# A change to a kernel

A Trainium2 kernel in raw Bass. Each change is traced through the code before it is run; then its result is given, and at the end why.

## The inputs

From the reference program:

~~~python
kernel_name = 'mk_metaformer_d2_conv_nhwc1024_r4_0cff22'
~~~

The reference program's inputs, by name, type and shape:

~~~text
x: float32 [4, 24, 16, 256]
L0_conv_W_qkv: float32 [256, 768]
L0_conv_W_proj: float32 [256, 256]
L0_conv_b_proj: float32 [256]
L0_ffn_gate_w: float32 [256, 8]
L0_ffn_gate_b: float32 [8]
L0_ffn_w1: float32 [8, 256, 1024]
L0_ffn_b1: float32 [8, 1024]
L0_ffn_w2: float32 [8, 1024, 256]
L0_ffn_b2: float32 [8, 256]
L1_conv_W_qkv: float32 [256, 768]
L1_conv_W_proj: float32 [256, 256]
L1_conv_b_proj: float32 [256]
L1_ffn_router_w: float32 [256, 8]
L1_ffn_W1: float32 [8, 256, 1344]
L1_ffn_b1: float32 [8, 1344]
L1_ffn_W2: float32 [8, 672, 256]
L1_ffn_b2: float32 [8, 256]
~~~

## The kernel

This version passes the check below. Parts that the changes do not touch are left out, as marked.

~~~python
from contextlib import ExitStack
import concourse.bass as bass
from concourse import mybir
F32 = mybir.dt.float32
F32R = mybir.dt.float32r
BF16 = mybir.dt.bfloat16
F16 = mybir.dt.float16
I32 = mybir.dt.int32
ALU = mybir.AluOpType
ACT = mybir.ActivationFunctionType
AX = mybir.AxisListType
P = 128
B, N, PIX, C = 4, 24, 16, 256
BN = B * N
TOKENS = B * N * PIX
TILES = TOKENS // P
KC = C // P
HEADS, HD = 16, 16
HPH = P // HD
GROUP = 4
HGROUPS = HEADS // GROUP
NPT = P // PIX
E, TOPK = 8, 2
PAIRS = TILES * TOPK
ACT_TILES = 8
MAX_BLOCKS = (TOKENS * TOPK + E * (P - 1)) // P
MIN_BLOCKS = TOKENS * TOPK // P
TABLE = MAX_BLOCKS + 3
TAB = MAX_BLOCKS + MAX_BLOCKS % 2
ROW_CHUNKS = 4
BUSY_LOAD, BUSY_TOP, BUSY_LIST, BUSY_GATHER, BUSY_LAYER, BUSY_LAST, BUSY_CHUNK = 18, 28, 16, 12, 4, 4, 5
XT_BANKS = (2, 3, 7, 0, 1, 4)
# ... lines 33 to 35 left out
SEED_ROWS = 4
V_BANKS = (6, 7, 4)
FOLD_MM, FOLD = 3, 7
# ... lines 39 to 44 stand in the diff
        self.kt = full + int(tail > 0)
        self.hidden = full * P + tail
        self.tiles = (slice(0, first_tiles), slice(first_tiles, self.kt))
        self.seed_wide = wide + (0 if tail else C)
FFN = [Ffn(wide=1024, full=8, tail=0, first_tiles=4, chunk=512), Ffn(wide=1344, full=5, tail=32, first_tiles=2, chunk=336)]
STACK_LOW, STACK_BIAS_LOW, STACK_ROWS = 64, 96, 98
WORDS = [KC * f.wide + f.kt * C for f in FFN]
SLOT_WORDS = max(WORDS)
SEED_WIDE = max(f.seed_wide for f in FFN)
LN_EPS = (1e-6, 1e-5)
class LayerSems:
    def __init__(self, sem, L):
# ... lines 57 to 59 left out
        self.std = sem(f"std_{L}")
        self.rstd = sem(f"rstd_{L}")
# ... lines 62 to 83 left out
        self.xn2 = sem(f"xn2_{L}")
        self.lg = sem(f"lg_{L}")
# ... lines 86 to 92 stand in the diff
        self.tab = sem(f"tab_{L}")
        self.seeded = sem(f"seeded_{L}")
# ... lines 95 to 121 left out
def metaformer(nc, x, conv_w, ffn_w, out):
    with ExitStack() as ctx:
        def sb(name, shape, dt=F32):
            return ctx.enter_context(nc.sbuf_tensor(name, shape, dt))
        def sem(name):
            return ctx.enter_context(nc.semaphore(name))
        banks = ctx.enter_context(nc.psum_tensor("banks", [P, 8, 512], F32))
        bank = [banks[:, i, :] for i in range(8)]
        w_hi = sb("w_hi", [P, SLOTS, SLOT_WORDS], F32R)
        w_lo = sb("w_lo", [P, SLOTS, SLOT_WORDS], F32R)
# ... lines 132 to 154 stand in the diff
        gated_bias = sb("gated_bias", [P, C])
        one_rows = sb("one_rows", [P, P])
        wroute = sb("wroute", [P, KC, E])
        broute = sb("broute", [P, E])
# ... lines 159 to 173 left out
        std = sb("std", [P, TILES])
        eps_col = sb("eps_col", [P, 2])
        rstd = sb("rstd", [P, TILES])
        less_mean = sb("less_mean", [P, TILES])
        xn2 = raw[:, 1, 0:TILES * C].rearrange("p (i c) -> p i c", i=TILES)
        logits = sb("logits", [P, TILES, E])
        all_ones = sb("all_ones", [P, P])
        b_col = sb("b_col", [P, KC])
# ... lines 182 to 210 stand in the diff
        tab_pieces = sb("tab_pieces", [1, TABLE], I32)
        tab_blocks = sb("tab_blocks", [1, 1], I32)
        id_sb = sb("id_sb", [P, 2, TAB])
        gather_tab = sb("gather_tab", [P, TABLE], I32)
        scatter_tab = sb("scatter_tab", [P, TABLE], I32)
        gate_tab = sb("gate_tab", [P, TABLE])
        xg = expert_io[:, 0:2 * C]
        y_rows = region_b[:, KC * TOKENS - PAIRS * P // 2:KC * TOKENS - PAIRS * P // 2 + 2 * C]
# ... lines 219 to 222 left out
        gcol = sb("gcol", [P, 1], I32)
        scol = sb("scol", [P, 4], I32)
# ... lines 225 to 227 left out
        other_batch = sb("other_batch", [B, GROUP, BN], BF16)
        after_or_at = sb("after_or_at", [P, P], BF16)
# ... lines 230 to 243 stand in the diff
        x_rows = x.rearrange("b n p c -> (b n p) c")
        out_rows = out.rearrange("b n p c -> (b n p) c")
# ... lines 246 to 255 left out
        x_part = sem("x_part")
        last_hot = sem("last_hot")
        stat = sem("stat")
        dve_chain = sem("dve_chain")
# ... lines 260 to 268 left out
        def wait_xn(eng, s, tiles):
            eng.wait_ge(s.xn, min(tiles, ACT_TILES))
            if tiles > ACT_TILES:
                eng.wait_ge(s.xn_dve, tiles - ACT_TILES)
# ... lines 273 to 277 left out
            return y_rows[:, half * C:(half + 1) * C]
        def y_sb(b):
# ... lines 280 to 289 stand in the diff
            with eng.Fori(begin, MIN_BLOCKS - end_less) as b:
                step(b)
            with eng.Fori(MIN_BLOCKS - end_less, MAX_BLOCKS - end_less) as b:
                with eng.If(b + end_less < blocks):
                    step(b)
                with eng.Else():
                    eng.nop()
        def block_loop(eng, step, lead, tab=None, gates=None):
# ... lines 298 to 302 left out
            if tab is not None:
                eng.wait_ge(tab, 3)
# ... lines 305 to 314 left out
        def for_pieces(eng, pieces, split):
            if pieces is None:
                return
            first, end = pieces
# ... lines 319 to 344 left out
        def _(sp):
            def load_x(L, src):
                v = src.rearrange("(i p) c -> p i c", p=P)
                s = lay[L]
                for done, a, b in zip(x_in, (0, 2, 4, 8), (2, 4, 8, TILES)):
                    sp.dma_start(xres[:, a:b, :], v[:, a:b, :]).then_inc(done, 16)
# ... lines 351 to 410 left out
            for L in range(2):
# ... lines 412 to 433 left out
                if L == 0:
                    load_conv(1)
                    sp.wait_ge(s.lg, 1)
# ... lines 437 to 443 left out
                if L == 0:
                    sp.wait_ge(s.w_lo, PIECES * E)
                    load_expert(1, 0, 0)
                    sp.wait_ge(s.tab, 2)
# ... lines 448 to 452 left out
            sp.wait_ge(lay[1].tab, 2)
# ... lines 454 to 456 left out
        def _(pool):
            cc = [0]
            def made(ins):
                cc[0] += 1
                ins.then_inc(made_seq, 1)
                pool.wait_ge(made_seq, cc[0])
# ... lines 463 to 471 left out
            made(pool.affine_select(out=in_batch[:, :], in_=in_batch[:, :], compare_op=ALU.is_ge, fill=0.0,
                                    base=0, pattern=[[1, BN]], channel_multiplier=-N))
            made(pool.affine_select(out=in_batch[:, :], in_=in_batch[:, :], compare_op=ALU.is_ge, fill=0.0,
                                    base=N - 1, pattern=[[-1, BN]], channel_multiplier=N))
            made(pool.memset(other_batch[:, :, :], 0.0))
            made(pool.affine_select(out=other_batch[:, :, :], in_=other_batch[:, :, :], compare_op=ALU.is_ge, fill=NEG,
                                    base=0, pattern=[[0, GROUP], [1, BN]], channel_multiplier=-N))
            made(pool.affine_select(out=other_batch[:, :, :], in_=other_batch[:, :, :], compare_op=ALU.is_ge, fill=NEG,
                                    base=N - 1, pattern=[[0, GROUP], [-1, BN]], channel_multiplier=N))
            pool.sem_inc(const_done, 1)
            made(pool.memset(after_or_at[:, :], -1.0))
            made(pool.affine_select(out=after_or_at[:, :], in_=after_or_at[:, :], compare_op=ALU.is_ge, fill=0.0,
                                    base=0, pattern=[[-1, P]], channel_multiplier=1))
# ... lines 485 to 502 stand in the diff
                w = WORDS[L] // PIECES
                for q in range(PIECES * SLOTS):
                    e, at = q // PIECES, slice((q % PIECES) * w, (q % PIECES + 1) * w)
                    pool.wait_ge(s.first_hi, q + 1)
                    if q == HELD_SPLIT:
                        pool.wait_ge(x_part, L + 1)
# ... lines 509 to 522 left out
                pool.wait_ge(s.tab, 1)
# ... lines 524 to 534 left out
                def scatter(b, rows, n):
# ... lines 536 to 541 left out
                    pool.indirect_dma_start(out=acc, out_offset=bass.IndirectOffsetOnAxis(ap=scol[:, n:n + 1], axis=0),
                                            in_=rows, in_offset=None, bounds_check=TOKENS - 1,
# ... lines 544 to 553 stand in the diff
                        scatter(b - 1, y_half(1 - half), 1 - half)
                blocks = block_count(pool)
                step(0)
                pool.wait_ge(s.tab, 3)
                step(1, 1)
                with pool.Fori(2, MIN_BLOCKS - 2, 2) as b:
# ... lines 560 to 574 left out
        def _(act):
# ... lines 576 to 583 left out
            for L in range(2):
# ... lines 585 to 587 left out
                def deviations(g, second):
                    act.wait_ge(s.var, TILES * second + 4 * (g + 1))
                    nc.scalar.activation(std[:, 4 * g:4 * g + 4], mean_var[:, 4 * g:4 * g + 4, 1], ACT.Sqrt,
                                         bias=eps_col[:, second:second + 1]).then_inc(s.std, 1)
                def normalise(tiles):
                    act.wait_ge(s.rstd, tiles.start // 4 + 1)
                    for i in tiles:
                        nc.scalar.activation(xn[:, i, :], xres[:, i, :], ACT.Identity,
                                             bias=less_mean[:, i:i + 1], scale=rstd[:, i:i + 1]).then_inc(s.xn, 1)
# ... lines 597 to 661 left out
                for j in range(0, 8, 2):
# ... lines 663 to 666 left out
                                   bank[j % 4][0:BN, :].rearrange("p (h q d) -> p h q d", h=2, q=PIX)
                                   ).then_inc(s.o_act, 1)
# ... lines 669 to 675 stand in the diff
                    nc.scalar.copy(outT[:, j // 4, :, 4 * (j % 4):4 * (j % 4) + 4].rearrange("p n q -> p q n"),
# ... lines 677 to 679 left out
                for g in range(3):
                    deviations(g, 1)
                    if g == 2:
                        act.wait_ge(s.std, 6)
                        nc.scalar.activation(table_out[:, 2 * L + 1:2 * L + 2], std[:, 0:1], ACT.Exp)
                    act.wait_ge(s.rstd, 4 + g)
# ... lines 686 to 701 stand in the diff
                                   ).then_inc(s.bias_hot, 1)
# ... lines 703 to 710 left out
                def seed(b, e, pair):
                    chunks = slice(2 * pair, 2 * pair + 2)
                    act.wait_ge(seed_in, e + (E * L + 1))
                    if after(b, 1):
                        act.wait_ge((s.h, s.silu)[pair] if L else s.h, 2 * b)
# ... lines 716 to 773 left out
        def _(dve):
# ... lines 775 to 779 left out
            for L in range(2):
                s, f = lay[L], FFN[L]
                def chain(ins):
                    nchain[0] += 1
                    ins.then_inc(dve_chain, 1)
                    dve.wait_ge(dve_chain, nchain[0])
                def sums_of(tiles):
                    for i in tiles:
                        nc.vector.bn_stats(stats[:, i, :], xres[:, i, :]).then_inc(stat, 1)
                    nstat[0] += len(tiles)
                def stats_of(tiles):
                    dve.wait_ge(stat, nstat[0])
                    for i in tiles:
                        nc.vector.bn_aggr(mean_var[:, i, :], stats[:, i, :]).then_inc(s.var, 1)
                def reciprocals(g, second):
                    dve.wait_ge(s.std, 3 * second + g + 1)
                    tiles = slice(4 * g, 4 * g + 4)
                    chain(nc.vector.reciprocal(rstd[:, tiles], std[:, tiles]))
                    if 3 * second + g < 5:
                        less_means(g)
                def less_means(g):
                    tiles = slice(4 * g, 4 * g + 4)
                    nc.vector.scalar_tensor_tensor(out=less_mean[:, tiles], in0=mean_var[:, tiles, 0], scalar=-1.0,
                                                   in1=rstd[:, tiles], op0=ALU.mult, op1=ALU.mult).then_inc(s.rstd, 1)
# ... lines 804 to 856 left out
                for k in range(KC):
                    nc.vector.tensor_tensor(qmask[:, HPH * k:HPH * (k + 1), :],
                                            qk[:, 0, k, :].unsqueeze(1).to_broadcast([P, HPH, BN]),
                                            q_mask[:, :].unsqueeze(2).to_broadcast([P, HPH, BN]),
                                            ALU.mult).then_inc(s.qm, 1)
# ... lines 862 to 868 left out
                def sm_back(g):
                    dve.wait_ge(s.expd, g + 1)
                    chain(nc.vector.reciprocal(row_sum[:, heads(g)], row_sum[:, heads(g)]))
                    nc.vector.tensor_tensor(probs[:, heads(g), :], probs[:, heads(g), :],
                                            row_sum[:, heads(g)].unsqueeze(2).to_broadcast([BN, GROUP, BN]),
                                            ALU.mult).then_inc(s.attn, 1)
# ... lines 875 to 888 left out
                nc.vector.tensor_copy(b_logit[:, :], bank[5][:, KC * E:KC * E + E]).then_inc(fold, 1)
                dve.wait_ge(s.v, PIX)
                nc.vector.tensor_copy(v_logits[:, :, :], v_sb[:, :, C:C + E]).then_inc(fold, 1)
                for g in range(3):
                    tiles = slice(4 * g, 4 * g + 4)
                    nc.vector.tensor_tensor(xres[:, tiles, :], xres[:, tiles, :],
                                            bproj[:, :].unsqueeze(1).to_broadcast([P, 4, C]), ALU.add).then_inc(s.b_added, 1)
# ... lines 896 to 907 left out
                dve.wait_ge(s.std, 3)
# ... lines 909 to 911 left out
                def tiles_bc(a):
                    return a.unsqueeze(2).to_broadcast([P, TILES, E])
                def experts_bc(a):
# ... lines 915 to 1008 stand in the diff
                chain(nc.vector.tensor_reduce(blk_e[:, 0, :], blk_cmp[:, :, :], AX.X, ALU.add))
                chain(nc.vector.tensor_scalar(tab_e[:, :], blk_e[:, 0, :], float(E - 1), None, ALU.min))
                nc.vector.tensor_scalar(tab_blocks[:, :], endblk[0:1, E - 1:E], -float(MIN_BLOCKS), None, ALU.add
                                        ).then_inc(s.tab, 1)
                if L == 0:
                    dve.wait_ge(s.exp8, 2)
                    chain(nc.vector.tensor_reduce(small[:, 1, :], prob8[:, :, :], AX.X, ALU.add))
                else:
                    dve.wait_ge(s.exp8, 1)
                    chain(nc.vector.tensor_scalar(small[:, 1, :], small[:, 0, :], 1.0, None, ALU.add))
                chain(nc.vector.reciprocal(gate[:, 0, :], small[:, 1, :]))
                chain(nc.vector.tensor_tensor(gate[:, 1, :], small[:, 0, :], gate[:, 0, :], ALU.mult))
# ... lines 1021 to 1027 stand in the diff
                    dve.wait_ge(s.xT_hi, b + 1)
                    nc.vector.tensor_tensor(xT_lo[:, :, :], bank[7][:, 0:C].rearrange("p (k s) -> p k s", k=KC),
                                            xT_hi[:, :, :].bitcast(F32), ALU.subtract).then_inc(s.xT_lo, 1)
# ... lines 1031 to 1038 left out
                def gate_bias(b):
# ... lines 1040 to 1042 left out
                        dve.wait_ge(s.e_sb, b)
                    nc.vector.tensor_scalar(gated_bias[:, :], seed_row(L, e % SEED_ROWS)[:, f.wide:f.wide + C],
# ... lines 1045 to 1052 stand in the diff
                chain(nc.vector.tensor_scalar(due, tab_e[:, 3:TABLE], float(PIECES), float(PIECES * (SLOTS - 1)),
                                              ALU.mult, ALU.subtract))
                chain(nc.vector.tensor_tensor(due, due, free[:, 0:TABLE - 3], ALU.min))
                chain(nc.vector.tensor_tensor(tab_pieces[:, 0:TABLE - 3], due, done[:, 0:TABLE - 3], ALU.max))
                chain(nc.vector.tensor_scalar(id_sb[:, 1, :], id_sb[:, 0, :], -1.0, float(BIG_ROW), ALU.is_equal, ALU.mult))
                chain(nc.vector.tensor_tensor(scatter_tab[:, 0:TAB], id_sb[:, 0, :], id_sb[:, 1, :], ALU.add))
                def gates():
# ... lines 1060 to 1063 left out
                    nc.vector.tensor_tensor(gate_tab[:, 0:TAB], id_sb[:, 1, :], gatep[:, 2, :], ALU.add
                                            ).then_inc(s.tab, 1)
                    dve.wait_ge(s.tab, 3)
                def last_onehot(b, n):
                    nc.vector.scalar_tensor_tensor(out=last_rel[:, n, :], in0=tile_first[:, :], scalar=-1.0,
                                                   in1=col(id_sb[:, 0, :], b).to_broadcast([P, TILES]),
                                                   op0=ALU.mult, op1=ALU.add).then_inc(last_hot, 1)
                    dve.wait_ge(last_hot, 2 * n + 1)
                    nc.vector.tensor_tensor(last_hots[n], iota[:, :].unsqueeze(1).to_broadcast([P, TILES, P]),
                                            last_rel[:, n, :].unsqueeze(2).to_broadcast([P, TILES, P]),
                                            ALU.is_equal).then_inc(last_hot, 1)
# ... lines 1075 to 1136 left out
        def _(pe):
# ... lines 1138 to 1154 left out
            for L in range(2):
# ... lines 1156 to 1198 left out
                for v in range(2):
                    for m in range(KC):
                        for k in range(KC):
                            o = (KC * v + m) * BN
                            mm = pe.matmul(bank[5][:, o:o + BN], wqkv[:, k, v * C + m * P:v * C + (m + 1) * P],
# ... lines 1204 to 1213 left out
                for kd in range(KC):
                    for k in range(KC):
                        mm = pe.transpose(bank[5][:, (KC * kd + k) * P:(KC * kd + k + 1) * P],
                                          wproj[:, k, kd * P:(kd + 1) * P], ident[:, :])
                mm.then_inc(fold_mm, 1)
# ... lines 1219 to 1225 left out
                for k in range(KC):
                    mm = pe.matmul(bank[5][:, KC * E:KC * E + E], all_ones[:, :], b_route[:, k, :],
                                   start=(k == 0), stop=(k == KC - 1))
                mm.then_inc(fold_mm, 1)
# ... lines 1230 to 1236 left out
                for j in range(8):
# ... lines 1238 to 1240 left out
                    for h in (2 * j, 2 * j + 1):
                        o = (h - 2 * j) * C
                        mm = pe.matmul(bank[j % 4][0:BN, o:o + C], attnT[:, h, :], v_sb[:, :, h * HD:(h + 1) * HD],
                                       start=True, stop=True)
                    mm.then_inc(s.av_mm, 1)
                for j in range(8):
# ... lines 1247 to 1252 left out
                    for q in range(4):
                        mm = pe.transpose(bank[4 + j % 4][:, q * BN:(q + 1) * BN], o_sb[:, q0 + q, k * P:(k + 1) * P],
                                          ident[0:BN, 0:BN])
                    mm.then_inc(s.oT_mm, 1)
# ... lines 1257 to 1259 left out
                for j in range(6):
                    if j >= 4:
                        pe.wait_ge(s.attn, HGROUPS + j - 3)
                    for i in range(2):
                        n = NPT * (2 * j + i)
                        for k in range(KC):
                            mm = pe.matmul(bank[2 * (j % 4) + i][:, 0:C + E], outT[:, k, n:n + NPT, :], wproj[:, k, :],
                                           start=(k == 0), stop=(k == KC - 1))
# ... lines 1268 to 1286 stand in the diff
                    pe.matmul(bank[n][:, :], busy_in[:, :],
                              busy_in[:, :].unsqueeze(1).to_broadcast([P, 512 // P, P]), start=True, stop=True
                              ).then_inc(swept, 1)
                keep_busy(BUSY_GATHER, 7)
                pe.wait_ge(s.tab, 2)
                def x_transpose(b, half):
# ... lines 1293 to 1298 left out
                    for k in range(KC):
                        mm = pe.transpose(bank[7][:, k * P:(k + 1) * P], rows[:, k * P:(k + 1) * P], ident[:, :])
                    mm.then_inc(s.xT_mm, 1)
# ... lines 1302 to 1304 left out
                def first_product(b, e):
# ... lines 1306 to 1309 left out
                    for n, c in enumerate(order):
# ... lines 1311 to 1313 left out
                        for k in range(KC):
                            mm = product(bank[c][:, 0:f.chunk], xT_hi[:, k, :], xT_lo[:, k, :], high[:, k, cs],
                                         low[:, k, cs], False, k == KC - 1, onto=True)
                        mm.then_inc(s.h_mm, 1)
                def h_transpose(b):
                    for j in range(2):
# ... lines 1320 to 1322 left out
                        for k in range(f.tiles[j].start, f.tiles[j].stop):
# ... lines 1324 to 1328 left out
                            mm = pe.transpose(bank[4 + j][0:rows, o:o + P], tile, ident[:, :])
                        mm.then_inc(s.hT_mm, 1)
                def second_product(b, e):
# ... lines 1332 to 1335 left out
                    for k in range(f.full):
# ... lines 1337 to 1339 left out
                        mm = product(bank[6][:, 0:C], hT_hi[:, k, :], hT_lo[:, k, :], high[:, k, :], low[:, k, :],
                                     k == 0, k == f.kt - 1)
                    if f.tail:
                        mm = pe.matmul(bank[6][:, 0:C], hT_hi[0:STACK_ROWS, f.full, :], high[0:STACK_ROWS, f.full, :],
                                       start=False, stop=True)
                    mm.then_inc(s.e_mm, 1)
# ... lines 1346 to 1353 left out
                    first_product(b + 1, e_new)
                blocks = block_count(pe)
# ... lines 1356 to 1366 stand in the diff
                pe.wait_ge(s.tab, 3)
                step(1, 0)
# ... lines 1369 to 1377 left out
                def last_rows(j, n):
                    for i in range(2):
                        mm = pe.matmul(bank[XT_BANKS[j]][:, i * C:(i + 1) * C], last_hots[n][:, 2 * j + i, :], last_y[n],
# ... lines 1381 to 1424 left out
~~~

## The check

Each version is built for the chip and then run in the instruction-level simulator with its race detector on. The run must end, and the outputs must be finite and agree with the reference within bounds. A version can fail by a data race, a semaphore race, a deadlock, NaN or inf, wrong values, a read of memory that it has not written, or a refusal by the build. The simulator fills memory that was never written with NaN and refuses most reads of bytes that still belong to an earlier tile.

## Change 1, to the kernel above

~~~diff
--- before.py
+++ after.py
@@ -39,6 +39,8 @@
 PIECES = 4
 NEG = -1.0e30
 BIG_ROW = 4096
+GROUPS = PAIRS // 2
+TO_BLOCK = 1.5 * 2.0 ** 30
 class Ffn:
     def __init__(self, wide, full, tail, first_tiles, chunk):
         self.wide, self.full, self.tail, self.chunk, self.chunks = wide, full, tail, chunk, wide // chunk
@@ -86,7 +88,7 @@
         self.top2 = sem(f"top2_{L}")
         self.exp8 = sem(f"exp8_{L}")
         self.cnt_mm = sem(f"cnt_mm_{L}")
-        self.blk_hot = sem(f"blk_hot_{L}")
+        self.gates = sem(f"gates_{L}")
         self.hot_rows = sem(f"hot_rows_{L}")
         self.hot_blk = sem(f"hot_blk_{L}")
         self.tab_mm = sem(f"tab_mm_{L}")
@@ -132,23 +134,25 @@
         raw = sb("raw", [P, 2, SLOT_WORDS])
         with nc.sbuf_tensor("seed_rows", [P, SEED_ROWS * SEED_WIDE], F32) as seed_rows:
             pass
-        xres = sb("xres", [P, TILES, C])
-        region_d = sb("region_d", [P, SEED_ROWS * SEED_WIDE - TILES * C])
+        xres_all = sb("xres", [P, TILES, C + E])
+        region_d = sb("region_d", [P, SEED_ROWS * SEED_WIDE - TILES * (C + E)])
+        xres = xres_all[:, :, 0:C]
+        x_logits = xres_all[:, :, C:C + E]
         with nc.sbuf_tensor("region_a", [P, 4096], F32) as region_a:
             pass
-        with nc.sbuf_tensor("onehot_blk", [P, PAIRS, 5, TAB], BF16) as onehot_blk:
+        with nc.sbuf_tensor("onehot_blk", [P, GROUPS, 4, TAB, 2], BF16) as onehot_blk:
             pass
         hT_hi = sb("hT_hi", [P, 8, P], F32R)
         hT_lo = sb("hT_lo", [P, 8, P], F32R)
         xT_hi = sb("xT_hi", [P, KC, P], F32R)
         xT_lo = sb("xT_lo", [P, KC, P], F32R)
         h_sb = sb("h_sb", [P, 1024])
-        blk_hot = sb("blk_hot", [P, PAIRS, TAB], BF16)
+        blk_hot = sb("blk_hot", [P, GROUPS, TAB, 2], BF16)
         region_a_rest = sb("region_a_rest", [P, 4096 - 2 * 1024 - 2 * C - 1024 - PAIRS * TAB // 2])
         with nc.sbuf_tensor("region_b", [P, KC * TOKENS], F32) as region_b:
             pass
         expert_io = sb("expert_io", [P, KC * TOKENS - PAIRS * P // 2])
-        onehot_row = sb("onehot_row", [P, PAIRS, P], BF16)
+        onehot_row = sb("onehot_row", [P, GROUPS, P, 2], BF16)
         wqkv = sb("wqkv", [P, KC, 3 * C + E])
         wproj = sb("wproj", [P, KC, C + E])
         bproj = sb("bproj", [P, C])
@@ -182,29 +186,29 @@
         b_route = sb("b_route", [P, KC, E])
         b_logit = sb("b_logit", [P, E])
         wprojT = sb("wprojT", [P, KC, C])
-        x_logits = sb("x_logits", [P, TILES, E])
         v_logits = sb("v_logits", [BN, PIX, E])
         lg2 = sb("lg2", [P, TILES, E])
         prob8 = sb("prob8", [P, TILES, E])
         past_io = expert_io[:, 2 * C + FFN[1].chunk * 2:]
         cand = past_io[:, 0:TILES * E].rearrange("p (i e) -> p i e", i=TILES)
         m_top = sb("m_top", [P, TOPK, TILES])
-        i_top = sb("i_top", [P, TOPK, TILES])
-        pick = sb("pick", [P, TOPK, E, TILES])
-        picked = sb("picked", [P, E, TILES], BF16)
+        pick = sb("pick", [P, TOPK, TILES, E], BF16)
+        nth = sb("nth", [P, TILES, E])
         gate = sb("gate", [P, TOPK, TILES])
         gate_part = sb("gate_part", [P, 3, TOPK, TILES], BF16)
         small = sb("small", [P, 4, TILES])
         incl = sb("incl", [P, E, TILES])
         place = sb("place", [P, E, TILES])
-        term = past_io[:, TILES * E:3 * TILES * E].rearrange("p (k e i) -> p k e i", k=TOPK, e=E)
-        cnt_i = sb("cnt_i", [P, 2, E], I32)
-        nblk = sb("nblk", [P, E])
+        slot_of = sb("slot_of", [P, TILES, E])
+        term = past_io[:, TILES * E:3 * TILES * E].rearrange("p (k i e) -> p k i e", k=TOPK, e=E)
+        padded = sb("padded", [P, E])
+        slots_of = sb("slots_of", [P, 1 + E])
+        first_slot = sb("first_slot", [P, 1 + E])
         endblk = sb("endblk", [P, E])
-        base = sb("base", [P, E])
-        slot_f = sb("slot_f", [P, TOPK, TILES])
-        slot_i = sb("slot_i", [P, 3, TOPK, TILES], I32)
-        rowblk = sb("rowblk", [P, 2, PAIRS])
+        slot_f = sb("slot_f", [P, PAIRS])
+        blk_slot = sb("blk_slot", [P, PAIRS])
+        less_blk = sb("less_blk", [P, PAIRS], BF16)
+        less_row = sb("less_row", [P, PAIRS], BF16)
         blk_cmp = sb("blk_cmp", [1, TABLE, E])
         blk_e = sb("blk_e", [1, 4, TABLE])
         tab_e = sb("tab_e", [1, TABLE], I32)
@@ -230,14 +234,14 @@
         ones = sb("ones", [P, P], BF16)
         iota_i = sb("iota_i", [P, P], I32)
         iota = sb("iota", [P, P])
-        expert_m8 = sb("expert_m8", [P, E])
         token_i = sb("token_i", [P, TILES], I32)
-        token_id = sb("token_id", [P, TILES])
+        token_id = sb("token_id", [P, TOPK, TILES], F16)
         tile_first = sb("tile_first", [P, TILES])
-        iota_bf = sb("iota_bf", [P, P], BF16)
+        less_iota = sb("less_iota", [P, P, 2], BF16)
         scan_keep = sb("scan_keep", [P, E, TILES])
+        tie_keep = sb("tie_keep", [P, TILES, E])
         busy_in = sb("busy_in", [P, P], BF16)
-        token_blk = onehot_blk[:, :, 0, :].bitcast(F16)
+        token_blk = onehot_blk[:, :, 0, :, :].bitcast(F16)
         xn_dram = nc.dram_tensor("xn_dram", [TOKENS, C], F32).ap()
         x_logits_dram = nc.dram_tensor("x_logits_dram", [BN * PIX, E], F32).ap()
         mid_dram = nc.dram_tensor("mid_dram", [TOKENS, C], F32).ap()
@@ -280,10 +284,10 @@
             return y_rows[:, bass.ds((b % 2) * C, C)] if register(b) else y_rows[:, (b % 2) * C:(b % 2 + 1) * C]
         def col(tab, b):
             return tab[:, bass.ds(b, 1)] if register(b) else tab[:, b:b + 1]
-        def blk_value(eng, v, value):
-            return eng.tensor_tensor(onehot_blk[:, :, v, :].rearrange("p (k i) b -> p k i b", k=TOPK),
-                                     blk_hot[:, :, :].rearrange("p (k i) b -> p k i b", k=TOPK),
-                                     value.unsqueeze(3).to_broadcast([P, TOPK, TILES, TAB]), ALU.mult)
+        def of_pair(a, j):
+            return a[:, j // 2, :, j % 2]
+        def pairs_bc(a, n):
+            return a.rearrange("p (g r) -> p g r", r=2).unsqueeze(2).to_broadcast([P, a.shape[1] // 2, n, 2])
         def block_count(eng):
             return eng.value_load(tab_blocks[0:1, 0:1], min_val=0, max_val=MAX_BLOCKS - MIN_BLOCKS) + MIN_BLOCKS
         def steps(eng, begin, end_less, blocks, step):
@@ -485,18 +489,22 @@
             made(pool.memset(ones[:, :], 1.0))
             made(pool.iota(iota_i[:, :], pattern=[[1, P]], base=0, channel_multiplier=0))
             made(pool.tensor_copy(iota[:, :], iota_i[:, :]))
-            made(pool.tensor_scalar(expert_m8[:, :], iota[:, 0:E], float(E), None, ALU.subtract))
             made(pool.iota(token_i[:, :], pattern=[[P, TILES]], base=0, channel_multiplier=0))
             made(pool.tensor_copy(tile_first[:, :], token_i[:, :]))
             made(pool.iota(token_i[:, :], pattern=[[P, TILES]], base=1, channel_multiplier=1))
-            made(pool.tensor_copy(token_id[:, :], token_i[:, :]))
-            made(pool.tensor_copy(iota_bf[:, :], iota_i[:, :]))
+            for k in range(TOPK):
+                made(pool.tensor_copy(token_id[:, k, :], token_i[:, :]))
+            for r in range(2):
+                made(pool.tensor_scalar(less_iota[:, :, r], iota[:, :], -1.0, None, ALU.mult))
             if SLOT_WORDS > WORDS[0]:
                 made(pool.memset(raw[:, :, WORDS[0]:SLOT_WORDS], 0.0))
             made(pool.memset(gather_tab[:, TAB:TABLE], 0))
             made(pool.memset(one_rows[:, :], 1.0))
             made(pool.memset(scan_keep[:, :, :], 1.0))
             made(pool.memset(scan_keep[:, :, 0:1], 0.0))
+            made(pool.memset(tie_keep[:, :, :], 1.0))
+            made(pool.memset(tie_keep[:, :, 0:1], 0.0))
+            made(pool.memset(slots_of[:, 0:1], 0.0))
             pool.sem_inc(const_done, 1)
             for L in range(2):
                 s = lay[L]
@@ -544,10 +552,6 @@
                                             oob_is_err=False, compute_op=ALU.add).then_inc(s.added, 16)
                 gather(0, 0)
                 gather(1, 1)
-                pool.wait_ge(s.blk_hot, 2)
-                for v in range(2):
-                    blk_value(nc.gpsimd, 2 + v, gate_part[:, v, :, :]).then_inc(s.hot_blk, 1)
-                    pool.wait_ge(s.hot_blk, v + 2)
                 def step(b, half=0):
                     gather(b + 2, half)
                     if after(b, 1):
@@ -669,7 +673,7 @@
                     if j < 4:
                         first_high(8 + L + j // 2, 9 + L + j // 2)
                 act.wait_ge(scores_dma, 16 * (2 * L + 1))
-                act.dma_start(x_logits[:, :, :], x_logits_dram.rearrange("(i p) e -> p i e", p=P)
+                act.dma_start(x_logits, x_logits_dram.rearrange("(i p) e -> p i e", p=P)
                               ).then_inc(scores_dma, 16)
                 for j in range(0, 8, 2):
                     act.wait_ge(s.oT_mm, j + 1)
@@ -686,16 +690,10 @@
                     for i in range(4 * g, 4 * g + 4):
                         nc.scalar.activation(xn2[:, i, :], xres[:, i, :], ACT.Identity,
                                              bias=less_mean[:, i:i + 1], scale=rstd[:, i:i + 1]).then_inc(s.xn2, 1)
-                act.wait_ge(s.top2, 1)
+                act.wait_ge(s.top2, 2)
                 if L == 0:
                     nc.scalar.activation(prob8[:, :, :], prob8[:, :, :], ACT.Exp).then_inc(s.exp8, 1)
                 nc.scalar.activation(small[:, 0, :], small[:, 0, :], ACT.Exp).then_inc(s.exp8, 1)
-                act.wait_ge(s.blk_hot, 1)
-                for i in range(TILES):
-                    pairs = slice(i, PAIRS, TILES)
-                    token = nc.scalar.activation(token_blk[:, pairs, :], blk_hot[:, pairs, :], ACT.Identity,
-                                                 scale=token_id[:, i:i + 1])
-                token.then_inc(s.hot_blk, 1)
                 act.wait_ge(s.tab, 2)
                 if f.tail:
                     nc.scalar.copy(bank[5][STACK_BIAS_LOW:P, 3 * P:4 * P], one_rows[STACK_BIAS_LOW:P, :]
@@ -915,94 +913,103 @@
                     return a.unsqueeze(1).to_broadcast([P, TILES, E])
                 dve.wait_ge(scores_dma, 32 * (L + 1))
                 dve.wait_ge(fold, FOLD * (L + 1))
-                chain(nc.vector.tensor_tensor(x_logits[:, :, :], x_logits[:, :, :], tiles_bc(std[:, :]), ALU.mult))
-                nc.vector.tensor_tensor(x_logits[:, :, :], x_logits[:, :, :], experts_bc(b_logit[:, :]), ALU.add
-                                        ).then_inc(x_part, 1)
+                chain(nc.vector.tensor_tensor(x_logits, x_logits, tiles_bc(std[:, :]), ALU.mult))
+                nc.vector.tensor_tensor(x_logits, x_logits, experts_bc(b_logit[:, :]), ALU.add).then_inc(x_part, 1)
                 dve.wait_ge(x_part, L + 1)
                 def add_projected(j):
                     dve.wait_ge(s.y_mm, j + 1)
                     pair = slice(2 * (j % 4), 2 * (j % 4) + 2)
                     tiles = slice(2 * j, 2 * j + 2)
-                    nc.vector.tensor_tensor(xres[:, tiles, :], xres[:, tiles, :], banks[:, pair, 0:C], ALU.add)
-                    nc.vector.tensor_tensor(logits[:, tiles, :], x_logits[:, tiles, :], banks[:, pair, C:C + E], ALU.add
+                    nc.vector.tensor_tensor(xres_all[:, tiles, :], xres_all[:, tiles, :], banks[:, pair, 0:C + E], ALU.add
                                             ).then_inc(s.attn, 1)
+                def top_two(cur):
+                    for k in range(TOPK):
+                        chain(nc.vector.tensor_reduce(m_top[:, k, :], cur, AX.X, ALU.max))
+                        chain(nc.vector.tensor_tensor(cand[:, :, :], cur, tiles_bc(m_top[:, k, :]), ALU.is_equal))
+                        chain(nc.vector.tensor_tensor_scan(nth[:, :, :].rearrange("p i e -> p (i e)"),
+                                                           tie_keep[:, :, :].rearrange("p i e -> p (i e)"),
+                                                           cand[:, :, :].rearrange("p i e -> p (i e)"),
+                                                           0.0, ALU.mult, ALU.add))
+                        first = nc.vector.scalar_tensor_tensor(out=pick[:, k, :, :], in0=nth[:, :, :], scalar=1.0,
+                                                               in1=cand[:, :, :], op0=ALU.is_equal, op1=ALU.mult)
+                        if k == 0:
+                            chain(first)
+                            chain(nc.vector.scalar_tensor_tensor(out=lg2[:, :, :], in0=pick[:, 0, :, :], scalar=NEG,
+                                                                 in1=cur, op0=ALU.mult, op1=ALU.add))
+                            cur = lg2[:, :, :]
+                    first.then_inc(s.top2, 1)
                 for j in range(6):
                     add_projected(j)
                     dve.wait_ge(s.attn, HGROUPS + j + 1)
+                    if L == 1 and j == 5:
+                        break
                     sums_of(range(2 * j, 2 * j + 2))
                     if j % 2 == 1:
                         stats_of(range(2 * j - 2, 2 * j + 2))
                     if j in (2, 4):
                         reciprocals(j // 2 - 1, 1)
-                reciprocals(2, 1)
-                dve.wait_ge(s.rstd, 5)
-                raw_logits = nc.vector.tensor_tensor(logits[:, :, :], logits[:, :, :], tiles_bc(rstd[:, :]), ALU.mult)
                 if L == 0:
+                    reciprocals(2, 1)
+                    dve.wait_ge(s.rstd, 5)
                     dve.wait_ge(const_done, 2)
-                    chain(raw_logits)
-                    raw_logits = nc.vector.tensor_tensor(logits[:, :, :], logits[:, :, :], experts_bc(broute[:, :]), ALU.add)
-                raw_logits.then_inc(s.lg, 1)
-                less_means(2)
-                dve.wait_ge(s.lg, 1)
-                cur = logits
-                for k in range(TOPK):
-                    chain(nc.vector.tensor_reduce(m_top[:, k, :], cur[:, :, :], AX.X, ALU.max))
-                    chain(nc.vector.tensor_tensor(cand[:, :, :], cur[:, :, :], tiles_bc(m_top[:, k, :]), ALU.is_equal))
-                    chain(nc.vector.tensor_tensor(cand[:, :, :], cand[:, :, :], experts_bc(expert_m8[:, :]), ALU.mult))
-                    chain(nc.vector.tensor_reduce(i_top[:, k, :], cand[:, :, :], AX.X, ALU.min))
-                    chain(nc.vector.tensor_tensor(pick[:, k, :, :].rearrange("p e i -> p i e"),
-                                                  experts_bc(expert_m8[:, :]), tiles_bc(i_top[:, k, :]), ALU.is_equal))
-                    if k == 0:
-                        chain(nc.vector.scalar_tensor_tensor(out=lg2[:, :, :],
-                                                             in0=pick[:, 0, :, :].rearrange("p e i -> p i e"),
-                                                             scalar=NEG, in1=logits[:, :, :],
-                                                             op0=ALU.mult, op1=ALU.add))
-                        cur = lg2
-                if L == 0:
+                    chain(nc.vector.tensor_tensor(logits[:, :, :], x_logits, tiles_bc(rstd[:, :]), ALU.mult))
+                    nc.vector.tensor_tensor(logits[:, :, :], logits[:, :, :], experts_bc(broute[:, :]), ALU.add
+                                            ).then_inc(s.lg, 1)
+                    less_means(2)
+                    dve.wait_ge(s.lg, 1)
+                    top_two(logits[:, :, :])
                     chain(nc.vector.tensor_tensor(prob8[:, :, :], logits[:, :, :], tiles_bc(m_top[:, 0, :]),
                                                   ALU.subtract))
-                nc.vector.tensor_tensor(small[:, 0, :], m_top[:, 1, :], m_top[:, 0, :], ALU.subtract).then_inc(s.top2, 1)
-                nc.vector.tensor_tensor(picked[:, :, :], pick[:, 0, :, :], pick[:, 1, :, :], ALU.add
-                                        ).then_inc(s.top2, 1)
+                    nc.vector.tensor_tensor(small[:, 0, :], m_top[:, 1, :], m_top[:, 0, :], ALU.subtract).then_inc(s.top2, 1)
+                else:
+                    top_two(x_logits)
+                    sums_of(range(10, 12))
+                    stats_of(range(8, 12))
+                    chain(nc.vector.tensor_tensor(small[:, 0, :], m_top[:, 1, :], m_top[:, 0, :], ALU.subtract))
                 dve.wait_ge(s.cnt_mm, 2)
                 from_here = bank[4][:, 0:E * TILES].rearrange("p (e i) -> p e i", e=E)
                 total = bank[4][:, E * TILES:2 * E * TILES].rearrange("p (e i) -> p e i", e=E)
                 flat = "p e i -> p (e i)"
                 chain(nc.vector.tensor_tensor_scan(incl[:, :, :].rearrange(flat), scan_keep[:, :, :].rearrange(flat),
                                                    total.rearrange(flat), 0.0, ALU.mult, ALU.add))
+                chain(nc.vector.tensor_scalar(padded[:, :], incl[:, :, TILES - 1], float(P) / 2 - 0.5, TO_BLOCK, ALU.add, ALU.add))
+                chain(nc.vector.tensor_scalar(slots_of[:, 1:1 + E], padded[:, :], TO_BLOCK, float(P), ALU.subtract, ALU.max))
                 chain(nc.vector.tensor_tensor(place[:, :, :], incl[:, :, :], from_here, ALU.add))
-                chain(nc.vector.tensor_scalar(cnt_i[:, 0, :], incl[:, :, TILES - 1], float(P - 1), None, ALU.add))
-                chain(nc.vector.tensor_scalar(cnt_i[:, 1, :], cnt_i[:, 0, :], 7, None, ALU.arith_shift_right))
-                chain(nc.vector.tensor_scalar(nblk[:, :], cnt_i[:, 1, :], 1.0, None, ALU.max))
-                chain(nc.vector.tensor_tensor_scan(endblk[:, :], scan_keep[:, 0, 1:1 + E], nblk[:, :], 0.0, ALU.mult, ALU.add))
-                chain(nc.vector.tensor_tensor(base[:, :], endblk[:, :], nblk[:, :], ALU.subtract))
-                chain(nc.vector.scalar_tensor_tensor(out=place[:, :, :], in0=base[:, :].unsqueeze(2)
-                                                     .to_broadcast([P, E, TILES]), scalar=float(P),
-                                                     in1=place[:, :, :], op0=ALU.mult, op1=ALU.add))
-                chain(nc.vector.tensor_tensor(term[:, :, :, :], place[:, :, :].unsqueeze(1)
-                                              .to_broadcast([P, TOPK, E, TILES]), pick[:, :, :, :], ALU.mult))
-                chain(nc.vector.tensor_reduce(slot_f[:, :, :], term[:, :, :, :].rearrange("p k e i -> p k i e"),
+                chain(nc.vector.tensor_tensor_scan(first_slot[:, :], scan_keep[:, 0, 1:2 + E], slots_of[:, :], 0.0,
+                                                   ALU.mult, ALU.add))
+                chain(nc.vector.tensor_tensor(slot_of[:, :, :].rearrange("p i e -> p e i"), place[:, :, :],
+                                              first_slot[:, 0:E].unsqueeze(2).to_broadcast([P, E, TILES]), ALU.add))
+                chain(nc.vector.tensor_tensor(term[:, :, :, :], slot_of[:, :, :].unsqueeze(1)
+                                              .to_broadcast([P, TOPK, TILES, E]), pick[:, :, :, :], ALU.mult))
+                chain(nc.vector.tensor_reduce(slot_f[:, :].rearrange("p (k i) -> p k i", k=TOPK), term[:, :, :, :],
                                               AX.X, ALU.add))
-                chain(nc.vector.tensor_copy(slot_i[:, 0, :, :], slot_f[:, :, :]))
-                chain(nc.vector.tensor_scalar(slot_i[:, 1, :, :], slot_i[:, 0, :, :], P - 1, None, ALU.bitwise_and))
-                chain(nc.vector.tensor_scalar(slot_i[:, 2, :, :], slot_i[:, 0, :, :], 7, None, ALU.arith_shift_right))
-                chain(nc.vector.tensor_copy(rowblk[:, :, :], slot_i[:, 1:3, :, :].rearrange("p v k i -> p v (k i)")))
-                nc.vector.tensor_tensor(blk_hot[:, :, :],
-                                        iota[:, 0:TAB].unsqueeze(1).to_broadcast([P, PAIRS, TAB]),
-                                        rowblk[:, 1, :].unsqueeze(2).to_broadcast([P, PAIRS, TAB]),
-                                        ALU.is_equal).then_inc(s.blk_hot, 1)
+                chain(nc.vector.tensor_scalar(blk_slot[:, :], slot_f[:, :], 0.5 - float(P) / 2, TO_BLOCK, ALU.add, ALU.add))
+                chain(nc.vector.tensor_scalar(less_blk[:, :], blk_slot[:, :], TO_BLOCK, -1.0 / P, ALU.subtract, ALU.mult))
+                chain(nc.vector.tensor_tensor(blk_hot[:, :, :, :], less_iota[:, 0:TAB, :].unsqueeze(1)
+                                              .to_broadcast([P, GROUPS, TAB, 2]), pairs_bc(less_blk[:, :], TAB), ALU.is_equal))
+                chain(nc.vector.scalar_tensor_tensor(out=less_row[:, :], in0=blk_slot[:, :], scalar=TO_BLOCK, in1=slot_f[:, :],
+                                                     op0=ALU.subtract, op1=ALU.subtract))
+                nc.vector.tensor_tensor(token_blk, blk_hot[:, :, :, :],
+                                        pairs_bc(token_id[:, :, :].rearrange("p k i -> p (k i)"), TAB), ALU.mult
+                                        ).then_inc(s.hot_blk, 1)
                 dve.wait_ge(s.y_mm, 6)
-                step_rows = PAIRS // ROW_CHUNKS
+                step_groups = GROUPS // ROW_CHUNKS
                 for c in range(ROW_CHUNKS):
-                    pairs = slice(c * step_rows, (c + 1) * step_rows)
-                    nc.vector.tensor_tensor(onehot_row[:, pairs, :],
-                                            iota[:, :].unsqueeze(1).to_broadcast([P, step_rows, P]),
-                                            rowblk[:, 0, pairs].unsqueeze(2).to_broadcast([P, step_rows, P]),
+                    groups = slice(c * step_groups, (c + 1) * step_groups)
+                    nc.vector.tensor_tensor(onehot_row[:, groups, :, :],
+                                            less_iota[:, :, :].unsqueeze(1).to_broadcast([P, step_groups, P, 2]),
+                                            pairs_bc(less_row[:, 2 * groups.start:2 * groups.stop], P),
                                             ALU.is_equal).then_inc(s.hot_rows, 1)
+                if L == 1:
+                    reciprocals(2, 1)
+                    dve.wait_ge(dve_chain, nchain[0])
+                    less_means(2)
+                    nc.vector.tensor_tensor(small[:, 0, :], small[:, 0, :], rstd[:, :], ALU.mult).then_inc(s.top2, 1)
                 dve.wait_ge(s.tab_mm, 1)
                 nc.vector.tensor_scalar(gather_tab[:, 0:TAB], bank[5][:, 0:TAB], -1.0, 0.0, ALU.add, ALU.max
                                         ).then_inc(s.tab, 1)
                 nc.vector.tensor_scalar(id_sb[:, 0, :], bank[5][:, 0:TAB], -1.0, None, ALU.add)
+                chain(nc.vector.tensor_scalar(endblk[:, :], first_slot[:, 1:1 + E], 1.0 / P, None, ALU.mult))
                 by_block = iota[0:1, 0:TABLE].unsqueeze(2).to_broadcast([1, TABLE, E])
                 chain(nc.vector.tensor_tensor(blk_cmp[:, :, :], by_block,
                                               endblk[0:1, :].unsqueeze(1).to_broadcast([1, TABLE, E]), ALU.is_ge))
@@ -1021,7 +1028,7 @@
                 for v in range(2):
                     chain(nc.vector.tensor_copy(gate_part[:, v, :, :], gate[:, :, :]))
                     chain(nc.vector.tensor_tensor(gate[:, :, :], gate[:, :, :], gate_part[:, v, :, :], ALU.subtract))
-                nc.vector.tensor_copy(gate_part[:, 2, :, :], gate[:, :, :]).then_inc(s.blk_hot, 1)
+                nc.vector.tensor_copy(gate_part[:, 2, :, :], gate[:, :, :]).then_inc(s.gates, 1)
                 dve.wait_ge(s.pool_split, PIECES * SLOTS)
                 dve.sem_inc(s.w_lo, PIECES * SLOTS)
                 def xT_low(b):
@@ -1045,8 +1052,11 @@
                                             col(gate_tab, b), None, ALU.mult).then_inc(s.gated, 1)
                     dve.wait_ge(s.gated, b + 1)
                 xT_low(0)
-                dve.wait_ge(s.blk_hot, 2)
-                blk_value(nc.vector, 4, gate_part[:, 2, :, :]).then_inc(s.hot_rows, 1)
+                dve.wait_ge(s.gates, 1)
+                for v in range(3):
+                    nc.vector.tensor_tensor(onehot_blk[:, :, 1 + v, :, :], blk_hot[:, :, :, :],
+                                            pairs_bc(gate_part[:, v, :, :].rearrange("p k i -> p (k i)"), TAB), ALU.mult
+                                            ).then_inc(s.hot_blk, 1)
                 done, due, free = blk_e[:, 1, :], blk_e[:, 2, 0:TABLE - 3], blk_e[:, 3, :]
                 chain(nc.vector.tensor_scalar(free, tab_e[:, :], float(PIECES), float(PIECES * (E - SLOTS)), ALU.mult, ALU.min))
                 chain(nc.vector.tensor_tensor_scan(done, ones[0:1, 0:TABLE], free, 0.0, ALU.add, ALU.min))
@@ -1268,19 +1278,20 @@
                     mm.then_inc(s.y_mm, 1)
                 pe.wait_ge(s.attn, HGROUPS + 4)
                 keep_busy(BUSY_TOP, 7)
-                pe.wait_ge(s.top2, 2)
+                pe.wait_ge(s.top2, 1)
                 if L == 0:
                     pe.wait_ge(const_done, 2)
                 for n, m in ((0, after_or_at), (1, ones)):
-                    pe.matmul(bank[4][:, n * E * TILES:(n + 1) * E * TILES], m[:, :],
-                              picked[:, :, :].rearrange("p e i -> p (e i)"), start=True, stop=True
-                              ).then_inc(s.cnt_mm, 1)
+                    for k in range(TOPK):
+                        mm = pe.matmul(bank[4][:, n * E * TILES:(n + 1) * E * TILES], m[:, :],
+                                       pick[:, k, :, :].rearrange("p i e -> p e i"), start=(k == 0), stop=(k == TOPK - 1))
+                    mm.then_inc(s.cnt_mm, 1)
                 keep_busy(BUSY_LIST, 0)
                 pe.wait_ge(s.hot_blk, 1)
                 for j in range(PAIRS):
                     if j % (PAIRS // ROW_CHUNKS) == 0:
                         pe.wait_ge(s.hot_rows, j // (PAIRS // ROW_CHUNKS) + 1)
-                    mm = pe.matmul(bank[5][:, 0:TAB], onehot_row[:, j, :], token_blk[:, j, :],
+                    mm = pe.matmul(bank[5][:, 0:TAB], of_pair(onehot_row, j), of_pair(token_blk, j),
                                    start=(j == 0), stop=(j == PAIRS - 1))
                 mm.then_inc(s.tab_mm, 1)
                 for n in range(4):
@@ -1356,11 +1367,9 @@
                 e_old, e_last = expert_of(blocks - 2), expert_of(blocks - 1)
                 x_transpose(0, 0)
                 first_product(0, expert_of(0))
-                pe.wait_ge(s.hot_blk, 3)
-                pe.wait_ge(s.hot_rows, ROW_CHUNKS + 1)
+                pe.wait_ge(s.hot_blk, 4)
                 for j in range(PAIRS):
-                    mm = pe.matmul(bank[6][:, 0:3 * TAB], onehot_row[:, j, :],
-                                   onehot_blk[:, j, 2:5, :].rearrange("p v b -> p (v b)"),
+                    mm = pe.matmul(bank[6][:, 0:3 * TAB], of_pair(onehot_row, j), onehot_blk[:, j // 2, 1:4, :, j % 2],
                                    start=(j == 0), stop=(j == PAIRS - 1))
                 mm.then_inc(s.tab_mm, 1)
                 step(0, 1)
~~~

### Trace

1. Hunks in order.
   - Constants: `GROUPS = PAIRS // 2` = 12, `TO_BLOCK` = 1.5·2^30.
   - Semaphore `blk_hot` becomes `gates`.
   - `xres_all` is [P,12,264], with `xres` and `x_logits` as views; `region_d` shrinks; `onehot_blk`, `blk_hot` and `onehot_row` gain a trailing pair index.
   - Routing buffers: `i_top`, `picked`, `cnt_i`, `nblk`, `base`, `slot_i`, `rowblk` go; `nth`, `slot_of`, `padded`, `slots_of`, `first_slot`, `blk_slot`, `less_blk`, `less_row` arrive.
   - Constants: `token_id` F16 per k, `less_iota`, `tie_keep`; `expert_m8`, `iota_bf` go.
   - Helpers `of_pair`, `pairs_bc` replace `blk_value`.
   - Pool: new constants, gate products removed.
   - ACT: DMA into the `x_logits` view, `top2` wait becomes 2, token products removed.
   - DVE: joint projected add, `top_two`, rounding by a large constant, token products, later layer-1 reciprocals, gate products.
   - PE: `top2` 1, two-term counts, strided one-hots, `hot_blk` 4.

2. Sizes. PAIRS = 24, MAX_BLOCKS = 4088//128 = 31, TAB = 32, TABLE = 34. SEED_WIDE = max(1280, 1344) = 1344, so the overlay is 5376 words: 3168 + 2208. `onehot_blk` takes 12·4·64·2 = 6144 bytes, inside `hT_hi` plus half of `hT_lo`. `blk_hot` and `onehot_row` keep their byte sizes, so the surrounding expressions still fit. Standalone buffers: about 488 words leave and 490 arrive, small growth; the total cannot be formed. Uses of `region_d` are left out.

3. Do the new constants exist before the first read? `tie_keep`, `less_iota`, `token_id` and `slots_of[:, 0:1]` are written through `made(...)` before the second `pool.sem_inc(const_done, 1)`. DVE executes `dve.wait_ge(const_done, 2)` in layer 0 before `top_two`. Token ids run 1 to 1536, exact in F16; -127..0 is exact in BF16.

4. Joint add: `xres_all[:, tiles, :]` is [P,2,264], and `banks[:, pair, 0:C + E]` is [P,2,264], one PSUM operand. For j = 0 banks 0,1; j = 3 banks 6,7; j = 5 banks 2,3, the banks PE fills for that j. The logits columns were completed under `dve.wait_ge(x_part, L + 1)`. One increment of `s.attn` per j remains, so PE's `HGROUPS + j - 3` count stands. DVE waits `HGROUPS + j + 1` before the layer-1 `break`, so all 12 tiles are complete for `top_two(x_logits)`.

5. Could `x_logits` now be trampled, lying under `seed_rows`? The layer-1 DMA into it follows `scores_dma`, whose scores stem from xn, from the layer-1 load of `xres` over that same region. Reads in the other direction: in layer 0 the only read of `x_logits` precedes `less_means(2)`, so all 12 `xn2` tiles come after it. In layer 1 `top_two` precedes `reciprocals(2, 1)`, so the last four `xn2` tiles come after it, but the first eight can come earlier through `rstd` 4 and 5. A seed load gated on all 12 is safe; one gated on eight would not be. The gate is among left-out lines, so this remains a risk, not a finding.

6. `top_two`, k = 0: the max; `cand` flags; the scan computes keep·state + cand, with keep 0 at e = 0, so each tile restarts. Flags 0,1,0,1 give nth 0,1,1,2; `(nth == 1) * cand` gives 0,1,0,0, the first maximum. `lg2` = NEG·pick + cur is finite. At k = 1, `pick[1]` increments `top2`. Each internal read follows a `chain`. DVE's later read of `pick[1]` in `term` is behind `cnt_mm` 2, which PE produces after `top2` 1.

7. `top2` counts. Layer 0: 1 from `pick[1]`, then a chained `prob8`, then 2 from `small`. Layer 1: 1 from `pick[1]`, 2 from `small * rstd`. PE needs 1 and ACT needs 2. Both increments are DVE's in one order, and the chains between separate them. These close.

8. Does the layer-1 reordering cycle? DVE: `top_two`, `sums_of(10..11)`, `stats_of(8..11)` giving var 24, `small`, wait `cnt_mm`, slots, rows, then `reciprocals(2, 1)` waiting `std` 6. ACT's g = 2 needs var 24, already raised, and produces `std` 6; it then waits `rstd` 6 from `less_means(2)` and `top2` 2. PE needs only `top2` 1 for counts, then `hot_blk` 1 and `hot_rows`, all before DVE's `tab_mm` wait. There is no cycle. `less_means(2)` has `dve.wait_ge(dve_chain, nchain[0])` before it, so `rstd` is complete. `s.lg` is no longer raised in layer 1; the printed waiter, `sp.wait_ge(s.lg, 1)`, stands under `if L == 0`.

9. Is choosing on unscaled layer-1 logits the same? Before, layer 1 multiplied all eight logits of a token by one positive `rstd` with no `broute`; the order is unchanged. The gate difference is multiplied by `rstd` before ACT's Exp, so the gate agrees up to rounding.

10. Counts: the PE moves `pick[:, k]` viewed as e,i; 8·12 = 96 columns, matching `bank[4][:, 0:96]`. Two terms per group, and the groups run one after the other. The Trainium skill's PSUM page says `first_mm` clears the bits of the zero region, not the data, so the second group's start leaves the first group's finished values. `after_or_at` holds -1, so incl + from_here is the zero-based rank.

11. Rounding: at 1.5·2^30 the fp32 spacing is 128. Count 0: 63.5 goes to 0, then max gives 128; 1: 64.5 to 128; 128: 191.5 to 128; 129: 192.5 to 256. Floors: slot 0: -63.5 to 0; 127: 63.5 to 0; 128: 64.5 to 128. No tie occurs because of the half. The Vector page gives FP32 internal compute, and these values are written to fp32 tiles before the subtraction. `less_blk` is at least -31 and `less_row` at least -127, exact in BF16; -0 equals 0.

12. First slots: `scan_keep[:, 0, 1:2 + E]` is indices 1..9 of 12, all ones; data is 0,s0..s7, so `first_slot[0]` = 0 and `first_slot[8]` is the total. `endblk` = first_slot[1..8]/128, chained before `blk_cmp`, and `tab_blocks` reads its last element.

13. Pair layout: `pairs_bc` on [P,24] gives [P,12,n,2]; j = 0 is group 0 r 0, j = 13 group 6 r 1, j = 23 group 11 r 1, as `of_pair` reads. Row chunks: 3 groups hold 6 pairs, and PE waits again at j = 0, 6, 12, 18. `less_row` slices run 0:6 through 18:24.

14. Token products: formerly ACT, now DVE after the chained `blk_hot`, raising `hot_blk` to 1. DVE already passed `y_mm` 6 through the adds, so attention data beneath `region_a` consumed for them is finished. Moving operand [P,32] has step 2, stationary [P,128] step 2; both step along the free dimension from partition 0. The skill's operand rule takes partitions from dim 0, which this obeys.

15. Gates: `s.gates` 1 after the third part; three products raise `hot_blk` to 2, 3, 4; PE waits 4. The moving slice [P,3,32] gives 96 columns v·32 + b, the previous layout. Planes 1..3 do not touch plane 0, which earlier token matmuls read. PE reads them before `step(0, 1)`, so the first `hT` write over them comes later. Pool's removed wait went with its removed products; `tab` 3 still gates its `step(1, 1)`.

16. Weighing: every printed count, layout, rounding case and ordering closes. The riskiest access is `x_logits` inside the seed overlay; `dve.wait_ge(x_part, L + 1)` and the place of `less_means(2)` close the printed side, leaving a chance of a race at an unseen partial seed gate. The forecast is a pass.

Verdict before the run: it passes the check (chance of passing: 77 in 100).

### Result

The version read memory that it had not written, or went out of bounds.

~~~text
RuntimeError: Attempt to read data for sbuf tensor tab_blocks (id: 71) accessed memory that's uninitialized
~~~

## Trying a fix

The message says that a read of `tab_blocks` met bytes never written; it names no engine. DVE writes `tab_blocks` after `gather_tab`, and that write raises `s.tab` to 2. `block_count(eng)` reads it with `value_load`. Pool passes `pool.wait_ge(s.tab, 1)`, which covers only `gather_tab`, issues two gathers and reaches `block_count(pool)`. Formerly `pool.wait_ge(s.blk_hot, 2)` stood between: DVE raised that count on `gate_part`, after `tab_blocks`. Change 1 removed this wait with the gate products, so the read is unguarded; `pool.wait_ge(s.tab, 3)` comes after it and after `step(0)`. A repair must order Pool's read after DVE's write. Waiting for `s.tab` 2 before the read does so directly, without holding the two gathers back. PE and ACT already wait for 2, as do SP's printed waits.

~~~diff
--- before.py
+++ after.py
@@ -557,4 +557,5 @@
                     if after(b, 1):
                         scatter(b - 1, y_half(1 - half), 1 - half)
+                pool.wait_ge(s.tab, 2)
                 blocks = block_count(pool)
                 step(0)
~~~

The increment to 2 belongs to the `tab_blocks` write, so the load finds its value in both layers. DVE reaches that write after `s.tab_mm` 1, which needs nothing from Pool's blocks, so no cycle arises. The increment to 3 is ordered after the two that are counted. No memory is added. What remains is a fault hidden so far: likely a seed load over `x_logits` under a left-out gate, or rounding in the new slot arithmetic. A pass is expected. Chance of passing: 85 in 100.

The patched version passed the check.

The run confirms that Pool's missing wait was the fault; the patched version was not run on a chip. The patch cures the fault: Pool's load now follows DVE's write. It gives up nothing of the change, and both first gathers still go out before the wait. No other printed `block_count` call lacks such a wait.

## Why change 1 failed

The Trainium skill's architecture page gives the rule: engines run in parallel and synchronize only through semaphores. Before the change, the wait for the gate parts also protected the load, by DVE's order alone. The uninitialized read belongs to layer 0, since by layer 1 the tensor has been written. A chip has the same race. A block count loaded too early would be leftover bytes, or in layer 1 layer 0's count; not run.

The trace in hindsight. Step 15 went wrong: "Pool's removed wait went with its removed products; `tab` 3 still gates its `step(1, 1)`." It took the wait to serve only `gate_part`, and credited a later wait without looking at what Pool executes before it.

Step 12 visited the write of `tab_blocks` but not its readers. Step 16's "every printed count, layout, rounding case and ordering closes" is therefore false. Step 5 is wrong where it says that in layer 0 all 12 `xn2` tiles come after the read of `x_logits`: `rstd` reaches 4 and 5 before that read there too, so only the last four, which need `rstd` 6, must follow it. The fault did not come from this. The seed-overlay risk left open in step 5 lies in lines the repair does not touch; the patched version passed, which settles only that run. Step 2's 488 and 490 words recount correctly as net figures.

To carry over. When a change deletes a semaphore wait along with the work beneath it, list every later access on that engine that the wait also ordered, register loads included, and check that a wait or other ordering which remains before each access still covers it.
